# A change to a kernel

A Trainium2 kernel in raw Bass. Each change is traced through the code before it is run; then its result is given, and at the end why.

## The inputs

From the reference program:

~~~python
kernel_name = 'mk_prb_d1_jaxref_r8_6bd542'
~~~

The reference program's inputs, by name, type and shape:

~~~text
L0_attn_x: float32 [8, 512, 128]
L0_attn_delta: float32 [128, 2, 1]
L0_attn_alpha: float32 [128, 2, 1]
L0_attn_beta: float32 [128, 2, 1]
L0_attn_gamma: float32 [128, 2]
L0_attn_omega: float32 [128]
L0_ffn_Wg: float32 [4, 128, 4]
L0_ffn_bg: float32 [4, 4]
L0_ffn_W1: float32 [4, 128, 512]
L0_ffn_b1: float32 [4, 512]
L0_ffn_W2: float32 [4, 512, 128]
L0_ffn_b2: float32 [4, 128]
~~~

## The kernel

This version passes the check below. Parts that the changes do not touch are left out, as marked.

~~~python
from contextlib import ExitStack
from collections import namedtuple
import concourse.bass as bass
from concourse import mybir
F32 = mybir.dt.float32
F32R = mybir.dt.float32r
BF16 = mybir.dt.bfloat16
I32 = mybir.dt.int32
ALU = mybir.AluOpType
ACT = mybir.ActivationFunctionType
AX_X = mybir.AxisListType.X
P = 128
E = 4
R = 4
FC = 4
BLK = 512
HALF = 256
TILES = 4
GROUPS = 2
NB = 4
NT = NB * TILES
GT = NB * BLK
# ... lines 23 to 29 left out
TR = 4
RW = 133
ID_COL = 128
GATE_COL = 129
LN_EPS = 1e-05
# ... lines 35 to 51 stand in the diff
    for p, (g, r) in enumerate(PHASES):
        first.append(len(jobs))
        if p == 0:
            jobs += [Job(p, g, "D", i, i // E, i % E, BLK, i) for i in range(NB * E)]
        else:
            for turn, name in enumerate(LAST_JOBS if p == LAST else SORTED_JOBS):
                full, i = name[0] == "F", int(name[1])
                jobs.append(Job(p, g, name[0], i, i // 2 if full else None, None, BLK if full else HALF, turn))
    return jobs, first
JOBS, FIRST = job_list()
DENSE = FIRST[1]
NJ = len(JOBS)
STEPS = FC * NJ
# ... lines 65 to 90 stand in the diff
ACT_LATER = 4
DVE_LATER = 3
# ... lines 93 to 99 stand in the diff
S_TURN = {("N", 0): 0} | {name: n + 1 for n, name in enumerate(S_AT)}
L_AT = {name: place + 2 for name, place in S_AT.items() if name[0] in "NP"}
# ... lines 102 to 110 stand in the diff
        if gate.key[:-1] == name[:-1] and gate.key[-1] <= name[-1] < gate.key[-1] + gate.nb:
            return n
# ... lines 113 to 121 stand in the diff
for _p in SORT_GATE:
    MISC += [(RANK_AT[_p], 1, "ranks", _p), (RANK_AT[_p] + 3, 0, "places", _p), (ORDER_AT[_p], 1, "order", _p),
             (ORDER_AT[_p] + 3, 0, "pick", _p), (JOBS_AT[_p], 1, "jobs", _p), (JOBS_AT[_p] + 3, 0, "table", _p)]
# ... lines 125 to 136 stand in the diff
FIRST_NUMBER = 9
IN_TURN = (0, 1, 6, 7, 2, 3, 4, 5)
TABLE_STEPS = 7
def ema_and_routed_ffn_kernel(nc, x, delta, alpha, beta, gamma, omega, Wg, bg, W1, b1, W2, b2, out):
    B, T, H = x.shape
    F = W1.shape[2]
    N = delta.shape[1]
    EMA_SCALE = (1.0 / N) ** 0.5
    ROWS = E * FC + E + 1
    assert (B, T, H, F, N) == (GROUPS * NB, BLK, P, FC * P, 2)
# ... lines 147 to 149 left out
    with ExitStack() as ctx:
        def sb(name, shape, dt=F32):
            return ctx.enter_context(nc.sbuf_tensor(name, shape, dt))
        def ps(name, shape):
            return ctx.enter_context(nc.psum_tensor(name, shape, F32))
        def sem(name):
            return ctx.enter_context(nc.semaphore(name))
        x_tok = sb("x_tok", [P, B * TILES, H])
        xn_T = sb("xn_T", [P, B * T])
        state = [sb(f"state{g}", [P, GT]) for g in range(GROUPS)]
        cur_hi = [sb(f"cur_hi{g}", [P, GT], F32R) for g in range(GROUPS)]
        cur_lo = [sb(f"cur_lo{g}", [P, GT], F32R) for g in range(GROUPS)]
# ... lines 162 to 179 left out
        weighted = sb("weighted", [P, TR, BLK])
# ... lines 181 to 205 left out
        ident_i = [sb(f"ident_i{g}", [P, NT], I32) for g in range(GROUPS)]
# ... lines 207 to 220 left out
        bn = sb("bn", [P, B * TILES, 6])
        mv = sb("mv", [P, B * TILES, 2])
        var_eps = sb("var_eps", [P, B * TILES])
        half_bits = sb("half_bits", [P, B * TILES], I32)
        newton = sb("newton", [P, B * TILES])
        rstd = sb("rstd", [P, B * TILES])
        ema_in = sb("ema_in", [P, 4, N])
        ema_e = sb("ema_e", [P, 2, N])
        ema_s = sb("ema_s", [P, 2, N])
        ema_pa = sb("ema_pa", [P, N])
# ... lines 231 to 242 stand in the diff
        spare = ps("spare", [P, BLK])
        misc = ps("misc", [P, BLK])
        logit_ps = [misc[:, g * NT * 2 * E:(g + 1) * NT * 2 * E].rearrange("p (t s e) -> p t s e", s=2, e=E)
                    for g in range(GROUPS)]
        rank_ps = misc[:, 256:256 + CLASSES * NT]
# ... lines 248 to 251 left out
        omega_col = cols[:, E * FC + E:ROWS]
# ... lines 253 to 261 left out
        job_b_in = [sem(f"job_b_in{n}") for n in range(WR)]
        gate_bc_in = [sem(f"gate_bc_in{n}") for n in range(GR)]
        gate_rows_out = sem("gate_rows_out")
        zero_gate_out = sem("zero_gate_out")
# ... lines 266 to 272 stand in the diff
        consts = sem("consts")
        table_consts = sem("table_consts")
        row_consts = sem("row_consts")
        stats = sem("stats")
# ... lines 277 to 286 left out
        ema_chain = sem("ema_chain")
        q_ready = sem("q_ready")
# ... lines 289 to 297 left out
        spare_full = sem("spare_full")
        spare_free = sem("spare_free")
# ... lines 300 to 320 left out
        ema_step = sem("ema_step")
        pre_tanh_done = sem("pre_tanh_done")
        def wait(eng, s, value):
            if value > 0:
                eng.wait_ge(s, value)
        def block_cols(b):
            return slice(b * BLK, (b + 1) * BLK)
        def tiles_of(b, nb=1):
            return slice(b * TILES, (b + nb) * TILES)
# ... lines 330 to 351 left out
        def _(sp):
# ... lines 353 to 355 left out
            sp.dma_start(x_tok[:, 0:TILES, :], x_v[:, 0]).then_inc(x_in[0], 16)
            load_w2(0)
            sp.dma_start(x_tok[:, tiles_of(1), :], x_v[:, 1]).then_inc(x_in[1], 16)
            for e in range(1, E):
                sp.dma_start(w1_raw[:, e], W1[e]).then_inc(w1_in[e], 16)
                load_w2(e)
            sp.wait_ge(side_in, 48)
# ... lines 363 to 370 left out
            def job_weights(j):
                job = JOBS[j]
                n = (j - DENSE) % WR
                if j == FIRST[job.p]:
                    sp.wait_ge(table_ready, 3 * job.p)
                k = job.i if job.kind == "F" else 8 + job.i
                e = from_table(job.p, k, E - 1)
                if j == DENSE:
                    sp.wait_ge(w_lo, 2 * E)
                    sp.wait_ge(b_ready, 2)
                if j >= DENSE + WR:
                    sp.wait_ge(z_full, FC * (j - WR + 1))
# ... lines 383 to 385 left out
                if j >= DENSE + WR:
                    sp.wait_ge(y_full, j - WR + 1)
                sp.dma_start(w_job[:, n, 2 * F:4 * F].bitcast(F32),
                             w_all[:, bass.ds(e, 1), 2 * F:4 * F].rearrange("p o f -> p (o f)").bitcast(F32)
                             ).then_inc(job_w2_in[n], 16)
                if j >= DENSE + WR:
                    sp.wait_ge(combined, j - WR + 1)
                sp.dma_start(b_job[:, n, :], b_all[:, bass.ds(e, 1), :].rearrange("p o f -> p (o f)")
                             ).then_inc(job_b_in[n], 16)
            def gates_out(name):
                n = G_EVENTS.index(name)
                b0, nb = (name[2], 1) if name[1] == 0 else (0, NB)
                sp.wait_ge(spare_free, T_TURN[name] + 1)
                for b in range(b0, b0 + nb):
                    k = (b - b0) * TILES
                    sp.dma_start(gate_rows[PHASES[name[1]][0]][b * E * BLK:(b + 1) * E * BLK]
                                 .rearrange("(e t p) -> t e p", e=E, p=P),
                                 gate_T[k:k + TILES, :].rearrange("t (e p) -> t e p", e=E)).then_inc(gate_rows_out, 16)
                sp.wait_ge(gate_rows_out, 16 * gate_stores(n))
            def broadcast_gate(j):
                job = JOBS[j]
                wait(sp, combined, j - GR + 1)
                if job.kind == "D":
                    start = (job.b * E + job.e) * BLK
                elif job.kind == "F":
                    start = from_table(job.p, 23 + job.i, ZERO_GATE - BLK)
                else:
                    start = from_table(job.p, 18 + job.i, ZERO_GATE)
# ... lines 414 to 425 stand in the diff
                    job_weights(j)
                if j > 0:
                    job = JOBS[j - 1]
                    if job.kind == "D" and job.e == 0:
                        gates_out(("G", 0, job.b))
                    if job.kind == "F" and job.i == 0:
# ... lines 432 to 438 stand in the diff
            pool.memset(ident[:], 0.0).then_inc(consts, 1)
            pool.wait_ge(consts, 1)
            pool.affine_select(out=ident[:], in_=ident[:], compare_op=ALU.not_equal, fill=1.0, base=0,
                               pattern=[[-1, P]], channel_multiplier=1).then_inc(consts, 1)
            pool.dma_start(wg_raw[:], Wg.rearrange("r h e -> h r e")).then_inc(gate_in, 16)
            pool.dma_start(bg_bc[:].rearrange("p r e -> p (r e)"),
                           bg.rearrange("r e -> (r e)").partition_broadcast(P)).then_inc(gate_in, 16)
            pool.dma_start(ema_in[:, 2, :], beta.rearrange("d n o -> d (n o)")).then_inc(ema_out_in, 16)
            pool.dma_start(ema_in[:, 3, :], gamma).then_inc(ema_out_in, 16)
            pool.memset(lower[:], 0.0).then_inc(consts, 1)
# ... lines 449 to 455 stand in the diff
                lo = w_all[:, e, 2 * F * second + F:2 * F * (second + 1)]
                if hi_here:
                    pool.wait_ge(raw_in[e], 16)
                    pool.tensor_copy(hi, raw[:, e]).then_inc(w_hi, 1)
# ... lines 460 to 464 left out
            def row_parts():
                pool.wait_ge(w_lo, 2 * E)
                for g in range(GROUPS):
                    pool.iota(ident_i[g][:], pattern=[[P, NT]], base=g * GT, channel_multiplier=1
# ... lines 469 to 471 left out
                    pool.tensor_copy(rows[g][:, :, ID_COL:ID_COL + 1].rearrange("p t o -> p (t o)"),
                                     ident_i[g][:]).then_inc(row_consts, 1)
            def sort_consts():
# ... lines 475 to 486 left out
                pool.tensor_scalar(number_f[:], ident[0:BHE, 0:BHE], float(FIRST_NUMBER), 1.0, ALU.mult,
                                   ALU.add).then_inc(table_consts, 1)
                pool.wait_ge(table_consts, 8)
                pool.tensor_tensor(number_m[:], number_f[:], before_f[0:BHE, 0:BHE], ALU.add).then_inc(table_consts, 1)
# ... lines 491 to 495 left out
            def job_consts():
# ... lines 497 to 509 left out
                count_up(unit[:, :, :, :, 2], [[8, NB], [1, 2], [2, E]], -ZERO_GATE // HALF)
                count_up(job_part("number"), [[0, BHE], [1, EXTRAS]], FIRST_NUMBER)
                pool.memset(job_part("coef"), 0.0).then_inc(table_consts, 1)
                count_up(gate_row[:].rearrange("o (b i) -> o b i", i=2), [[E * BLK, NB], [0, 2]], 0)
# ... lines 514 to 518 left out
                for c, pair in enumerate(PAIRS):
                    for i, e in enumerate(pair):
# ... lines 521 to 524 left out
                pool.wait_ge(table_consts, 47)
                pool.tensor_copy(every_4th[:], number_f[:, 0:2 * NB]).then_inc(table_consts, 1)
                pool.dma_start(job_c_dram.rearrange("(o p) w -> o p w", o=1), job_c_row).then_inc(job_c_out, 16)
            def job_units():
                pool.wait_ge(job_c_out, 16)
# ... lines 530 to 542 stand in the diff
                    n = b * TILES + t
                    ins = pool.tensor_scalar(rows[b // NB][:, n % NT, 0:H], x_tok[:, n, :], mv[:, n, 0:1],
                                             rstd[:, n:n + 1], ALU.subtract, ALU.mult)
                ins.then_inc(xn_ready, 1)
            def state_copy(b):
                pool.wait_ge(spare_free, T_TURN["N", b] + 1)
                pool.tensor_copy(state[0][:, block_cols(b)], xn_T[:, block_cols(b)]).then_inc(state_copied, 1)
            def split_lo(name):
                g, b = where(name)
                src = xn_T[:, name[1] * BLK:(name[1] + 1) * BLK] if name[0] == "N" else state[g][:, block_cols(b)]
                pool.wait_ge(cur_hi_ready, S_TURN[name] + 1)
                pool.tensor_tensor(cur_lo[g][:, block_cols(b)], src, cur_hi[g][:, block_cols(b)].bitcast(F32),
                                   ALU.subtract).then_inc(cur_ready, 1)
            half_at = pool.alloc_register("half_at")
            def add(j):
                job = JOBS[j]
                if job.kind == "X":
# ... lines 560 to 562 left out
                    cols_at = bass.ds(pool.snap(half_at, min_val=0, max_val=GT - HALF), HALF)
# ... lines 564 to 566 left out
                wait(pool, added, j)
                if job.kind == "D":
                    pool.wait_ge(state_copied, job.b + 1)
                pool.tensor_tensor(state[job.g][:, cols_at], state[job.g][:, cols_at], weighted[:, j % TR, 0:job.n],
                                   ALU.add).then_inc(added, 1)
            def scatter(p, t):
                g = PHASES[p][0]
                if t == 0:
                    pool.wait_ge(position_ready, p)
                    pool.wait_ge(gate_ready, SORT_GATE[p] + 1)
# ... lines 577 to 579 left out
                    else:
                        pool.wait_ge(spare_free, T_TURN["P", p - 2, NB - 1] + 1)
                pool.indirect_dma_start(sorted_rows[g], bass.IndirectOffsetOnAxis(ap=position_i[g][:, t:t + 1], axis=0),
                                        rows[g][:, t, :], None).then_inc(scattered, 16)
            def load_sorted(p):
                g = PHASES[p][0]
                pool.wait_ge(scattered, 16 * NT * p)
                for b in range(NB):
                    pool.dma_start(rows[g][:, tiles_of(b), :],
                                   sorted_rows[g][b * BLK:(b + 1) * BLK].rearrange("(t p) w -> p t w", p=P)
                                   ).then_inc(row_in[b], 16)
            def gather(p, t):
                g = PHASES[p][0]
                if t == 0:
# ... lines 594 to 600 stand in the diff
                for t in range(b * TILES, (b + 1) * TILES):
                    pool.indirect_dma_start(out_rows[0:(g + 1) * GT], bass.IndirectOffsetOnAxis(ap=ident_i[g][:, t:t + 1], axis=0),
                                            x_tok[:, g * NT + t, :], None).then_inc(out_done, 16)
            state_copy(0)
            row_parts()
            for b in (4, 5, 6, 7):
                ln_apply(b)
            for s in range(STEPS):
# ... lines 609 to 616 stand in the diff
                    sort_consts()
                if s == 9:
                    ln_apply(3)
                if s == 15:
                    job_consts()
                if s == 24:
                    job_units()
                for name, when in S_AT.items():
                    if when == s:
                        if name[0] == "N" and name[1] < NB:
                            state_copy(name[1])
# ... lines 628 to 640 stand in the diff
                            finish(p, b)
            add(NJ - 1)
            for b in range(NB):
                if T_AT["P", LAST, b] + DVE_LATER + 1 >= STEPS:
                    finish(LAST, b)
            pool.wait_ge(out_done, 16 * B * TILES)
        @block.scalar
        def _(act):
            act.dma_start(w1_raw[:, 0], W1[0]).then_inc(w1_in[0], 16)
            for n, v in enumerate((delta, alpha)):
                act.dma_start(ema_in[:, n, :], v.rearrange("d n o -> d (n o)")).then_inc(ema_coef_in, 16)
            act.dma_start(side[0:E * FC, :], b1.rearrange("e (c p) -> (e c) p", p=P)).then_inc(side_in, 16)
            act.dma_start(side[E * FC:E * FC + E, :], b2).then_inc(side_in, 16)
            act.dma_start(side[E * FC + E:ROWS, :], omega.rearrange("(o p) -> o p", o=1)).then_inc(side_in, 16)
# ... lines 655 to 659 left out
            def from_spare(name):
                act.wait_ge(spare_full, T_TURN[name] + 1)
                if name == ("N", 0):
                    act.wait_ge(cur_ready, 1)
                g, b = where(name)
                if name[0] == "N":
                    dst = xn_T[:, name[1] * BLK:(name[1] + 1) * BLK]
                    src = spare[:]
                elif name[0] == "I":
                    if name == ("I", 1, 0):
                        act.wait_ge(job_c_out, 16)
                    dst, src = state[g][:, block_cols(b)], spare[:]
                elif name[0] == "G":
                    n = G_EVENTS.index(name)
                    wait(act, gate_rows_out, 16 * gate_stores(n - 1))
                    nt = TILES if name[1] == 0 else NT
                    dst, src = gate_T[0:nt, :], spare[0:nt, :]
                else:
                    dst = rows[g][:, tiles_of(b), 0:H]
                    src = spare[:].rearrange("p (t h) -> p t h", h=H)
                nc.scalar.copy(dst, src).then_inc(spare_free, 1)
# ... lines 681 to 683 left out
            act.wait_ge(consts, 2)
# ... lines 685 to 688 left out
            from_spare(("N", 0))
            act.wait_ge(cols_ready, 1)
            nc.scalar.copy(b_all[:, :, 0:FC], cols[:, 0:E * FC].rearrange("p (e c) -> p e c", c=FC)).then_inc(b_ready, 1)
            nc.scalar.copy(b_all[:, :, FC:FC + 1].rearrange("p e o -> p (e o)"),
                           cols[:, E * FC:E * FC + E]).then_inc(b_ready, 1)
            act.wait_ge(b_ready, 2)
            def gate_tanh_of(n):
                gate = GATES[n]
                act.wait_ge(gate_arg_done, n + 1)
# ... lines 698 to 704 stand in the diff
                    job = JOBS[j]
                    zs = z[:, s % ZR, 0:job.n]
                    if c == 0 and job.kind != "D":
                        act.wait_ge(job_b_in[slot(job)], 16 * uses(j))
                    bias = b_all[:, job.e, c:c + 1] if job.kind == "D" else b_job[:, slot(job), c:c + 1]
# ... lines 710 to 712 left out
                        act.wait_ge(gelu_done, s + 1)
                        nc.scalar.copy(h_hi[:, s % ZR, 0:job.n], zs).then_inc(hi_act, 1)
                    if s == 0:
                        gate_tanh_of(0)
                    for name, when in T_AT.items():
                        if by_act(name) and name != ("N", 0) and when + ACT_LATER == s:
                            from_spare(name)
# ... lines 720 to 728 stand in the diff
                n0 = b * TILES
                for t in range(n0, n0 + TILES):
                    ins = dve.bn_stats(bn[:, t, :], x_tok[:, t, :])
                ins.then_inc(stats, 1)
                dve.wait_ge(stats, 2 * IN_TURN[b] + 1)
                for t in range(n0, n0 + TILES):
                    ins = dve.bn_aggr(mv[:, t, :], bn[:, t, :])
                ins.then_inc(stats, 1)
            def ln_rsqrt(k, b0, nb):
                here = tiles_of(b0, nb)
                n0 = RSQRT_STEPS * k
                dve.wait_ge(stats, 2 * (IN_TURN[b0] + nb))
                dve.tensor_scalar(var_eps[:, here], mv[:, here, 1], LN_EPS, None, ALU.add).then_inc(rstd_step, 1)
# ... lines 742 to 745 left out
                dve.tensor_scalar(rstd[:, here].bitcast(I32), half_bits[:, here], -1.0, float(RSQRT_MAGIC),
                                  ALU.mult, ALU.add).then_inc(rstd_step, 1)
                for i in range(NEWTON):
                    n = n0 + 3 + 3 * i
                    dve.wait_ge(rstd_step, n)
                    dve.scalar_tensor_tensor(out=newton[:, here], in0=rstd[:, here], scalar=-0.5, in1=rstd[:, here],
                                             op0=ALU.mult, op1=ALU.mult).then_inc(rstd_step, 1)
                    dve.wait_ge(rstd_step, n + 1)
                    dve.tensor_tensor(newton[:, here], newton[:, here], var_eps[:, here],
                                      ALU.mult).then_inc(rstd_step, 1)
                    dve.wait_ge(rstd_step, n + 2)
                    dve.scalar_tensor_tensor(out=rstd[:, here], in0=newton[:, here], scalar=1.5, in1=rstd[:, here],
                                             op0=ALU.add, op1=ALU.mult).then_inc(rstd_step, 1)
# ... lines 759 to 773 left out
            dve.wait_ge(spare_full, 1)
            dve.tensor_copy(cur_hi[0][:, 0:BLK], spare[:]).then_inc(cur_hi_ready, 1)
# ... lines 776 to 782 left out
            dve.wait_ge(consts, 4)
            def ema_coefficients():
                dve.wait_ge(ema_exp, 1)
                dve.wait_ge(ema_out_in, 32)
                dve.tensor_scalar(ema_s[:], ema_e[:], 1.0, None, ALU.add).then_inc(ema_chain, 1)
                dve.wait_ge(ema_chain, 1)
                dve.reciprocal(ema_e[:], ema_s[:]).then_inc(ema_chain, 1)
                dve.wait_ge(ema_chain, 2)
                dve.tensor_tensor(ema_pa[:], ema_e[:, 0, :], ema_e[:, 1, :], ALU.mult).then_inc(ema_chain, 1)
                dve.wait_ge(ema_chain, 3)
                dve.tensor_scalar(ema_q[:], ema_pa[:], -1.0, 1.0, ALU.mult, ALU.add).then_inc(q_ready, 1)
                dve.tensor_tensor(ema_c[:, 0, :], ema_e[:, 0, :], ema_in[:, 2, :], ALU.mult).then_inc(ema_chain, 1)
                dve.tensor_scalar(ema_c[:, 1, :], ema_in[:, 3, :], EMA_SCALE, 0.5, ALU.mult,
                                  ALU.mult).then_inc(ema_chain, 1)
                dve.wait_ge(ema_chain, 5)
                dve.tensor_tensor(ema_c[:, 2, :], ema_c[:, 0, :], ema_c[:, 1, :], ALU.mult).then_inc(ema_chain, 1)
                dve.wait_ge(cols_ready, 1)
                dve.tensor_scalar(omega_half[:], omega_col, 0.5, None, ALU.mult).then_inc(ema_chain, 1)
            def misc_written(kind, key):
                for other, done in (("logits", logits_full), ("ranks", rank_full), ("order", order_full), ("jobs", jobs_full)):
                    wait(dve, done, misc_before(kind, key, other))
            def gates(n, part):
# ... lines 805 to 810 left out
                if part == 0:
                    misc_written("gates", n)
                    bias = bg_bc[:, r:r + 1, :].broadcast_to([P, nt, E])
                    dve.tensor_tensor(lg[:, here, :], logit_ps[g][:, here, 0, :], bias, ALU.add).then_inc(gate_step, 1)
                    dve.wait_ge(gate_step, g0 + 1)
                    dve.tensor_tensor(lg[:, here, :], logit_ps[g][:, here, 1, :], lg[:, here, :],
                                      ALU.add).then_inc(logits_taken, 1)
                if part == 1:
# ... lines 819 to 823 left out
                    dve.tensor_tensor(ties[:, here], ties[:, here], lower[:].unsqueeze(1).broadcast_to([P, nt, E, E]),
                                      ALU.mult).then_inc(gate_step, 1)
                if part == 2:
                    dve.wait_ge(gate_step, g0 + 5)
                    dve.tensor_tensor(beats[:, here], beats[:, here], ties[:, here], ALU.add).then_inc(gate_step, 1)
                    dve.wait_ge(gate_step, g0 + 6)
                    dve.tensor_reduce(rank[:, here, :], beats[:, here], AX_X, ALU.add).then_inc(gate_step, 1)
# ... lines 831 to 834 left out
                    dve.tensor_scalar(half_sel[:, here, :], rank[:, here, :], 2.0, 0.5, ALU.is_lt,
                                      ALU.mult).then_inc(gate_step, 1)
                if part == 3:
                    dve.wait_ge(gate_step, g0 + 9)
                    dve.tensor_tensor(below_sel[:, here, :], below[:, here, :], half_sel[:, here, :],
                                      ALU.mult).then_inc(gate_step, 1)
                    dve.wait_ge(gate_step, g0 + 10)
                    dve.tensor_reduce(gap[:, here], below_sel[:, here, :], AX_X, ALU.add).then_inc(gap_done, 1)
# ... lines 843 to 846 left out
            def gate_weights(n):
# ... lines 848 to 852 left out
                dve.scalar_tensor_tensor(out=rows[g][:, here, GATE_COL:GATE_COL + E], in0=gate_tanh[:, here, :],
                                         scalar=1.0, in1=half_sel[:, here, :], op0=ALU.add,
                                         op1=ALU.mult).then_inc(gate_ready, 1)
            def classes(n):
# ... lines 857 to 860 left out
                dve.scalar_tensor_tensor(out=member[:, 0:3, here], in0=chosen(0, 1).broadcast_to([P, 3, nt]), scalar=4.0,
                                         in1=chosen(1, 4), op0=ALU.mult, op1=ALU.mult).then_inc(class_step, 1)
                dve.scalar_tensor_tensor(out=member[:, 3:5, here], in0=chosen(3, 4).broadcast_to([P, 2, nt]), scalar=4.0,
                                         in1=chosen(1, 3), op0=ALU.mult, op1=ALU.mult).then_inc(class_step, 1)
                dve.scalar_tensor_tensor(out=member[:, 5:6, here], in0=chosen(1, 2), scalar=4.0,
                                         in1=chosen(2, 3), op0=ALU.mult, op1=ALU.mult).then_inc(class_step, 1)
            def count_members(p):
# ... lines 868 to 870 left out
                dve.tensor_tensor_scan(so_far[:].rearrange("p c t -> p (c t)"), restart[:].rearrange("p c t -> p (c t)"),
                                       member[:].rearrange("p c t -> p (c t)"), 0.0, ALU.mult,
                                       ALU.add).then_inc(member_ready, 1)
            def positions(p, part):
                n0 = 4 * (p - 1)
                if part == 0:
                    misc_written("places", p)
                    dve.tensor_tensor_scan(ends[:], six[:], total_ps, 0.0, ALU.mult, ALU.add).then_inc(rank_step, 1)
# ... lines 879 to 881 left out
                    dve.tensor_tensor(place[:], rank_ps.rearrange("p (c t) -> p c t", c=CLASSES),
                                      starts[:].unsqueeze(2).broadcast_to([P, CLASSES, NT]),
                                      ALU.add).then_inc(rank_taken, 1)
                if part == 1:
                    dve.wait_ge(rank_taken, p)
                    dve.tensor_tensor(place[:], place[:], member[:], ALU.mult).then_inc(rank_step, 1)
                    dve.wait_ge(rank_step, n0 + 3)
                    dve.tensor_reduce(position[:], place[:].rearrange("p c t -> p t c"), AX_X,
                                      ALU.add).then_inc(rank_step, 1)
                    dve.wait_ge(rank_step, n0 + 4)
                    dve.tensor_copy(position_i[PHASES[p][0]][:], position[:]).then_inc(position_ready, 1)
            def job_part(name):
                return job_c[:, JC[name][0]:JC[name][1]].rearrange("p (k c) -> p k c", c=CLASSES)
            def table(p, part):
                n0 = TABLE_STEPS * (p - 1)
                if part == 0:
# ... lines 898 to 904 left out
                    dve.tensor_tensor(in_a[:], in_a[:], in_b[:], ALU.mult).then_inc(table_step, 1)
                    dve.wait_ge(table_step, n0 + 3)
                    dve.tensor_tensor(in_a[:], in_a[:], job_part("coef"), ALU.mult).then_inc(table_step, 1)
                if part == 1:
                    dve.wait_ge(table_step, n0 + 4)
                    wait(dve, jobs_full, p - 1)
# ... lines 911 to 913 left out
                if part == 2:
                    misc_written("pick", p)
                    dve.tensor_tensor(pick[:], job_c[:, JC["number"][0]:JC["number"][1]],
                                      order_ps.broadcast_to([BHE, EXTRAS]), ALU.is_equal).then_inc(picked, 1)
                if part == 3:
# ... lines 919 to 921 left out
                    dve.tensor_scalar(here[:, 13:18], jobs_ps[:, 13:18], float(HALF), None, ALU.mult).then_inc(table_ready, 1)
                    dve.tensor_scalar(here[:, 18:23], jobs_ps[:, 18:23], float(HALF), float(ZERO_GATE), ALU.mult,
                                      ALU.add).then_inc(table_ready, 1)
                    dve.scalar_tensor_tensor(out=here[:, 23:31], in0=jobs_ps[:, 0:8], scalar=float(BLK), in1=gate_row[:],
                                             op0=ALU.mult, op1=ALU.add).then_inc(table_ready, 1)
            def idents(p):
                g = PHASES[p][0]
                for b in range(NB):
                    dve.wait_ge(row_in[b], 16 * p)
                dve.tensor_copy(ident_i[g][:], rows[g][:, :, ID_COL:ID_COL + 1].rearrange("p t o -> p (t o)")
                                ).then_inc(ident_ready, 1)
            def split_hi(name):
                g, b = where(name)
                src = xn_T[:, name[1] * BLK:(name[1] + 1) * BLK] if name[0] == "N" else state[g][:, block_cols(b)]
                if name[0] == "P":
                    dve.wait_ge(added, block_done(name[1], b))
                else:
                    dve.wait_ge(spare_free, T_TURN[name] + 1)
                dve.tensor_copy(cur_hi[g][:, block_cols(b)], src).then_inc(cur_hi_ready, 1)
            def combine(j):
                job = JOBS[j]
                b2_col = b_all[:, job.e, FC:FC + 1] if job.kind == "D" else b_job[:, slot(job), FC:FC + 1]
                if j == 0:
                    dve.wait_ge(b_ready, 2)
                if job.kind != "D":
                    dve.wait_ge(job_b_in[slot(job)], 16 * uses(j))
                dve.wait_ge(y_full, j + 1)
                dve.wait_ge(gate_bc_in[j % GR], 16 * (j // GR + 1))
                wait(dve, added, j + 1 - TR)
# ... lines 951 to 989 stand in the diff
                gates(0, part)
            for s in range(STEPS):
                j, c = divmod(s, FC)
                job = JOBS[j]
# ... lines 994 to 1022 left out
                    ln_rsqrt(3, 2, 2)
                for name, when in S_AT.items():
                    if when == s:
                        split_hi(name)
                for n, gate in enumerate(GATES):
# ... lines 1028 to 1058 stand in the diff
                    add_rows(LAST, b)
        @block.tensor
        def _(pe):
            pe.wait_ge(consts, 2)
            def warm_up(count):
                for _ in range(count):
                    pe.transpose(z[:, ZR - 1, 0:P], ident[:], ident[:])
            def to_spare(name):
                turn = T_TURN[name]
                wait(pe, spare_free, turn)
                if name == ("N", 1):
                    pe.wait_ge(cur_ready, 1)
                if name[0] == "N":
# ... lines 1072 to 1076 left out
                    src = [rows[g][:, b * TILES + t, 0:H] for t in range(TILES)]
                elif name[0] == "P":
                    g, b = where(name)
                    pe.wait_ge(added, block_done(name[1], b))
                    src = [state[g][:, b * BLK + t * P:b * BLK + (t + 1) * P] for t in range(TILES)]
                elif name[0] == "I":
                    g, b = where(name)
                    pe.wait_ge(row_in[b], 16 * name[1])
                    src = [rows[g][:, b * TILES + t, 0:H] for t in range(TILES)]
                elif name[0] == "G":
                    g, b = where(name)
                    if name[1] == 0:
                        pe.wait_ge(gate_ready, (1, 2, 4, 5)[b])
                        here = tiles_of(b)
                    else:
                        for k in range(NB):
                            pe.wait_ge(row_in[k], 16 * name[1])
                        here = tiles_of(0, NB)
# ... lines 1095 to 1102 stand in the diff
            def misc_read(kind, key):
                for other, done, times in (("gates", logits_taken, 1), ("places", rank_taken, 1), ("pick", picked, 1),
                                           ("table", table_ready, 3)):
                    wait(pe, done, times * misc_before(kind, key, other))
            def logits(name):
# ... lines 1108 to 1114 left out
                w = wg_split[:, GATES[n].r, :, :].rearrange("p s e -> p (s e)")
                for t in range(TILES):
                    here = slice(b * BLK + t * P, b * BLK + (t + 1) * P)
                    dst = logit_ps[g][:, b * TILES + t].rearrange("p s e -> p (s e)")
# ... lines 1119 to 1121 left out
            def ranks(p):
# ... lines 1123 to 1126 left out
                pe.matmul(total_ps, ones_m[:], so_far[:, :, NT - 1:NT].rearrange("p c o -> p (c o)"), start=True,
# ... lines 1128 to 1148 left out
            def up(s):
                j, c = divmod(s, FC)
                job = JOBS[j]
                if c == 0:
                    if job.kind == "D" and job.e == 0:
                        pe.wait_ge(cur_ready, S_TURN["N", job.b] + 1)
                    if job.kind == "F":
                        pe.wait_ge(cur_ready, S_TURN["I", job.p, job.b] + 1)
                    if job.kind == "X":
                        pe.wait_ge(cur_ready, S_TURN["I", job.p, NB - 1] + 1)
# ... lines 1159 to 1168 left out
            def down(s):
                j, c = divmod(s, FC)
                job = JOBS[j]
                if c == 0:
# ... lines 1173 to 1176 left out
                    wait(pe, combined, j + 1 - YR)
# ... lines 1178 to 1217 left out
def kernel(**inputs):
# ... lines 1219 to 1224 left out
    for name in _INS:
        a = _np.ascontiguousarray(inputs[name])
        arrays[f"in_{name}_dram"] = a
        args.append(nc.dram_tensor(f"in_{name}_dram", a.shape, _mybir.dt.from_np(a.dtype), kind="ExternalInput").ap())
    for i, (shape, dtype) in enumerate(_OUTS):
        dt = _mybir.dt.from_np(_np.dtype(dtype))
        args.append(nc.dram_tensor(f"out_{i}_dram", shape, dt, kind="ExternalOutput").ap())
# ... lines 1232 to 1235 left out
~~~

## The check

Each version is built for the chip and then run in the instruction-level simulator with its race detector on. The run must end, and the outputs must be finite and agree with the reference within bounds. A version can fail by a data race, a semaphore race, a deadlock, NaN or inf, wrong values, a read of memory that it has not written, or a refusal by the build. The simulator fills memory that was never written with NaN and refuses most reads of bytes that still belong to an earlier tile.

## Change 1, to the kernel above

~~~diff
--- before.py
+++ after.py
@@ -35,17 +35,16 @@
 RSQRT_MAGIC = 0x5F3759DF
 NEWTON = 3
 RSQRT_STEPS = 3 + 3 * NEWTON
-EMA_STEPS = 7
+EMA_STEPS = 6
 GATE_STEPS = 10
 CLASS_STEPS = 3
-CH = 256
 ZERO_GATE = NB * E * BLK
 PHASES = [(0, 0), (1, 0), (0, 1), (1, 1), (0, 2), (1, 2), (0, 3), (1, 3)]
 LAST = len(PHASES) - 1
 FINAL_PHASES = (LAST - 1, LAST)
 PAIRS = [(0, 1), (0, 2), (0, 3), (1, 3), (2, 3), (1, 2)]
-SORTED_JOBS = "F0 F1 F2 X0 X1 F3 X2 X3 X4 F4 F5 F6 F7".split()
-LAST_JOBS = "F0 F1 X0 X1 X2 X3 X4 F2 F3 F4 F5 F6 F7".split()
+SORTED_JOBS = "F0 F1 F2 F3 X0 X1 F4 X2 X3 X4 F5 F6 F7".split()
+LAST_JOBS = "F0 F1 F2 F3 X0 X1 X2 X3 X4 F4 F5 F6 F7".split()
 Job = namedtuple("Job", "p g kind i b e n turn")
 def job_list():
     jobs, first = [], []
@@ -65,26 +64,33 @@
 def block_done(p, b):
     return 1 + max(j for j, job in enumerate(JOBS) if job.p == p and (job.kind == "X" or job.b == b))
 def hi_on_dve(s):
-    return False
+    return JOBS[s // FC].kind == "X" and s % FC == 3
 def ph(p, n):
     return FC * FIRST[p] + n if p <= LAST else STEPS + n
 T_AT = {("N", 0): -4, ("N", 1): 1, ("N", 4): 5, ("N", 5): 7, ("N", 6): 10, ("N", 7): 13, ("N", 2): 16, ("N", 3): 26,
-        ("G", 0, 0): 3, ("G", 0, 1): 15, ("G", 0, 2): 30, ("G", 0, 3): 42,
+        ("G", 0, 0): 3, ("G", 0, 1): 15, ("G", 0, 2): 33, ("G", 0, 3): 42,
         ("P", 0, 0): 18, ("P", 0, 1): 34, ("P", 0, 2): 50, ("P", 0, 3): ph(1, 2)}
 for _b in range(NB):
     T_AT["I", 1, _b] = (55, 57, 60, 62)[_b]
 T_AT["G", 1, 0] = 56
 for _p in range(1, LAST + 1):
     for _b in range(NB):
-        T_AT["P", _p, _b] = ph(_p, (38, 40, 46, 54)[_b])
+        T_AT["P", _p, _b] = ph(_p, (41, 43, 50, 54)[_b])
         if _p < LAST:
-            T_AT["I", _p + 1, _b] = ph(_p, (42, 45, 48, 50)[_b])
+            T_AT["I", _p + 1, _b] = ph(_p, (47, 52, 56, 59)[_b])
     if _p < LAST:
-        T_AT["G", _p + 1, 0] = ph(_p, 43)
+        T_AT["G", _p + 1, 0] = ph(_p, 48)
 for _b in range(NB):
-    T_AT["P", LAST, _b] = ph(LAST, (31, 38, 46, 52)[_b])
-for _c in range(16):
-    T_AT["A", _c] = ph(1 + _c // 3, (9, 30, 52)[_c % 3])
+    T_AT["P", LAST, _b] = ph(LAST, (38, 40, 46, 52)[_b])
+EMA_PHASE = (1, 2, 3, 4, 5, 6, 7, 7)
+EMA_AT = {b: [ph(EMA_PHASE[b], n) for n in (24, 25, 27, 30, 34, 37)] for b in range(GROUPS * NB)}
+EMA_TANH_AT = {b: ph(EMA_PHASE[b], 37) for b in EMA_AT}
+for _b in EMA_AT:
+    T_AT["A", _b] = ph(EMA_PHASE[_b], 37)
+EMA_AT[6] = [ph(LAST, n) for n in (0, 1, 2, 3, 4, 7)]
+EMA_AT[7] = [ph(LAST, n) for n in (6, 8, 9, 11, 13, 17)]
+EMA_TANH_AT |= {6: ph(LAST, 7), 7: ph(LAST, 17)}
+T_AT |= {("A", 6): ph(LAST, 8), ("A", 7): ph(LAST, 17)}
 T_AT = dict(sorted(T_AT.items(), key=lambda kv: kv[1]))
 T_TURN = {name: n for n, name in enumerate(T_AT)}
 G_EVENTS = [name for name in T_AT if name[0] == "G"]
@@ -93,7 +99,7 @@
 S_AT = {}
 for _name, _at in T_AT.items():
     if _name[0] in "NI" and _name != ("N", 0):
-        S_AT[_name] = _at + 5
+        S_AT[_name] = _at + 4
     elif _name[0] == "P" and _name[1] not in FINAL_PHASES:
         S_AT[_name] = _at + 2
 S_AT = dict(sorted(S_AT.items(), key=lambda kv: kv[1]))
@@ -102,9 +108,9 @@
 L_AT = dict(sorted(L_AT.items(), key=lambda kv: kv[1]))
 Gate = namedtuple("Gate", "key g r b0 nb start")
 GATES = [Gate(("N", 0), 0, 0, 0, 1, None), Gate(("N", 1), 0, 0, 1, 1, 11), Gate(("N", 4), 1, 0, 0, 4, 23),
-         Gate(("N", 2), 0, 0, 2, 1, 27), Gate(("N", 3), 0, 0, 3, 1, 36)]
+         Gate(("N", 2), 0, 0, 2, 1, 29), Gate(("N", 3), 0, 0, 3, 1, 36)]
 for _p in range(LAST - 1):
-    GATES.append(Gate(("P", _p, 0), PHASES[_p][0], PHASES[_p][1] + 1, 0, 4, ph(_p + 1, 9)))
+    GATES.append(Gate(("P", _p, 0), PHASES[_p][0], PHASES[_p][1] + 1, 0, 4, ph(_p + 1, 7)))
 G_TURN = {gate.key: n for n, gate in enumerate(GATES)}
 def gate_of(name):
     for n, gate in enumerate(GATES):
@@ -113,9 +119,9 @@
     raise KeyError(name)
 SORT_GATE = {p: G_TURN["N", 4] if p == 1 else G_TURN["P", p - 2, 0] for p in range(1, LAST + 1)}
 GROUP_GATES = list(SORT_GATE.values())
-RANK_AT = {p: GATES[SORT_GATE[p]].start + 6 for p in SORT_GATE}
-ORDER_AT = {p: ph(p - 1, 36) for p in SORT_GATE}
-JOBS_AT = {p: ph(p - 1, 39) for p in SORT_GATE}
+RANK_AT = {p: GATES[SORT_GATE[p]].start + 3 for p in SORT_GATE}
+ORDER_AT = {p: ph(p - 1, 40 if p == 1 else 20) for p in SORT_GATE}
+JOBS_AT = {p: ORDER_AT[p] + 3 for p in SORT_GATE}
 MISC = [(-4, 1, "logits", ("N", 0)), (-3, 0, "gates", 0)]
 MISC += [(place, 1, "logits", name) for name, place in L_AT.items()]
 MISC += [(gate.start, 0, "gates", n) for n, gate in enumerate(GATES) if n > 0]
@@ -125,12 +131,10 @@
 MISC = [(kind, key) for _, _, kind, key in sorted(MISC, key=lambda entry: entry[:2])]
 def misc_before(kind, key, other):
     return sum(k == other for k, _ in MISC[:MISC.index((kind, key))])
-EMA_AT = [(0, 2, 5, 6, 7, 9), (20, 21, 22, 23, 26, 29), (44, 45, 46, 47, 49, 51)]
-EMA_TANH_AT = (9, 28, 51)
-SCATTER_AT = {p: RANK_AT[p] + 5 for p in SORT_GATE}
-SCATTERS_A_STEP = 2
-LOAD_AT = {p: SCATTER_AT[p] + 9 for p in SORT_GATE}
-GATHER_AT = {LAST - 1: ph(LAST - 1, 0), LAST: ph(LAST, 4)}
+SCATTER_AT = {p: [ph(p - 1, n) for n in (14, 15, 17, 19, 21, 23, 24, 25, 27, 29, 31, 33, 35, 37, 39, 41)] for p in SORT_GATE}
+SCATTER_AT[1] = [31 + n + n // 3 for n in range(NT)]
+LOAD_AT = {p: SCATTER_AT[p][-1] + 1 for p in SORT_GATE}
+GATHER_AT = {LAST - 1: [ph(LAST - 1, 1 + n // 2) for n in range(NT)], LAST: [ph(LAST, 24 + n) for n in range(NT)]}
 JC = {"hi": (0, 18), "lo": (18, 36), "coef": (36, 54), "unit": (54, 57), "number": (57, 62)}
 JCW = 62
 BHE = NB * 2 * E
@@ -231,12 +235,11 @@
         ema_q = sb("ema_q", [P, N])
         ema_c = sb("ema_c", [P, 3, N])
         omega_half = sb("omega_half", [P, 1])
-        q_tab = sb("q_tab", [P, N, 1 + CH])
-        zeros = sb("zeros", [P, 1 + CH])
-        ema = sb("ema", [P, N, 1 + CH])
-        pre = sb("pre", [P, CH])
-        pre_tanh = sb("pre_tanh", [P, CH])
-        attn = sb("attn", [P, 2, CH])
+        zeros = weighted[0:1, TR - 1, 0:HALF]
+        ema = sb("ema", [P, N, T])
+        pre = sb("pre", [P, T])
+        pre_tanh = sb("pre_tanh", [P, T])
+        attn = sb("attn", [P, T])
         warm = sb("warm", [P, 1])
         z = ps("z", [P, ZR, BLK])
         y = ps("y", [P, YR, BLK])
@@ -266,7 +269,7 @@
         scattered = sem("scattered")
         row_in = [sem(f"row_in{b}") for b in range(NB)]
         x_stored = [sem(f"x_stored{g}") for g in range(GROUPS)]
-        x_gathered = sem("x_gathered")
+        x_gathered = [sem(f"x_gathered{b}") for b in range(NB)]
         job_c_out = sem("job_c_out")
         job_c_in = sem("job_c_in")
         out_done = sem("out_done")
@@ -414,12 +417,12 @@
                 src = gate_rows[job.g][start:start + BLK] if job.kind == "D" else gate_rows[job.g][bass.ds(start, job.n)]
                 sp.dma_start(gate_bc[:, j % GR, 0:job.n], src.partition_broadcast(P)).then_inc(gate_bc_in[j % GR], 16)
             def store_x(b):
-                sp.wait_ge(spare_free, T_TURN["A", 2 * b + 1] + 1)
+                sp.wait_ge(spare_free, T_TURN["A", b] + 1)
                 sp.dma_start(out_v[b], x_tok[:, tiles_of(b), :]).then_inc(x_stored[b // NB], 16)
             sp.wait_ge(consts, 5)
             for g in range(GROUPS):
                 sp.dma_start(gate_rows[g][ZERO_GATE:ZERO_GATE + HALF].rearrange("(o f) -> o f", o=1),
-                             zeros[0:1, 0:HALF]).then_inc(zero_gate_out, 16)
+                             zeros).then_inc(zero_gate_out, 16)
             sp.wait_ge(zero_gate_out, 32)
             for j in range(NJ + 1):
                 if DENSE <= j < NJ:
@@ -432,7 +435,7 @@
                         gates_out(("G", job.p, 0))
                     broadcast_gate(j - 1)
                 for b in range(B):
-                    if j == T_AT["A", 2 * b + 1] // FC + 3:
+                    if j == T_AT["A", b] // FC + 3:
                         store_x(b)
         @block.gpsimd
         def _(pool):
@@ -449,7 +452,7 @@
             pool.wait_ge(consts, 3)
             pool.affine_select(out=lower[:], in_=lower[:], compare_op=ALU.is_ge, fill=1.0, base=0,
                                pattern=[[-1, E], [1, E]], channel_multiplier=0).then_inc(consts, 1)
-            pool.memset(zeros[:], 0.0).then_inc(consts, 1)
+            pool.memset(zeros, 0.0).then_inc(consts, 1)
             def split_weights(e, second, hi_here):
                 raw, raw_in = (w2_raw, w2_in) if second else (w1_raw, w1_in)
                 hi = w_all[:, e, 2 * F * second:2 * F * second + F]
@@ -530,13 +533,6 @@
                 pool.dma_start(job_c[:], job_c_dram).then_inc(job_c_in, 16)
                 pool.wait_ge(job_c_in, 16)
                 pool.tensor_copy(units[:], job_c[:, JC["unit"][0]:JC["unit"][1]]).then_inc(table_consts, 1)
-            def scan_multiplier():
-                pool.wait_ge(consts, 5)
-                pool.wait_ge(q_ready, 1)
-                for n in range(N):
-                    pool.tensor_scalar(q_tab[:, n, :], zeros[:], ema_q[:, n:n + 1], None, ALU.add).then_inc(consts, 1)
-                pool.wait_ge(consts, 5 + N)
-                pool.memset(q_tab[:, :, 0:1], 0.0).then_inc(q_ready, 1)
             def ln_apply(b):
                 pool.wait_ge(rstd_step, RSQRT_STEPS * (3 if b >= 4 else 4))
                 for t in range(TILES):
@@ -594,7 +590,7 @@
                     pool.wait_ge(ident_ready, p - FINAL_PHASES[0] + 1)
                     pool.wait_ge(x_stored[g], 16 * NB)
                 pool.indirect_dma_start(x_tok[:, g * NT + t, :], None, out_rows[0:(g + 1) * GT],
-                                        bass.IndirectOffsetOnAxis(ap=ident_i[g][:, t:t + 1], axis=0)).then_inc(x_gathered, 16)
+                                        bass.IndirectOffsetOnAxis(ap=ident_i[g][:, t:t + 1], axis=0)).then_inc(x_gathered[t // TILES], 16)
             def finish(p, b):
                 g = PHASES[p][0]
                 pool.wait_ge(spare_free, T_TURN["P", p, b] + 1)
@@ -609,8 +605,6 @@
                 j, c = divmod(s, FC)
                 if c == 2 and j > 0:
                     add(j - 1)
-                if s == 4:
-                    scan_multiplier()
                 if s == 5:
                     ln_apply(2)
                 if s == 6:
@@ -628,13 +622,13 @@
                         split_lo(name)
                 for p in SORT_GATE:
                     for t in range(NT):
-                        if SCATTER_AT[p] + t // SCATTERS_A_STEP == s:
+                        if SCATTER_AT[p][t] == s:
                             scatter(p, t)
                     if LOAD_AT[p] == s:
                         load_sorted(p)
                 for p in FINAL_PHASES:
                     for t in range(NT):
-                        if GATHER_AT[p] + t // SCATTERS_A_STEP == s:
+                        if GATHER_AT[p][t] == s:
                             gather(p, t)
                     for b in range(NB):
                         if T_AT["P", p, b] + DVE_LATER + 1 == s:
@@ -698,7 +692,7 @@
                 nc.scalar.activation(gate_tanh[:, tiles_of(gate.b0, gate.nb), :],
                                      gate_arg[:, tiles_of(gate.b0, gate.nb), :], ACT.Tanh).then_inc(tanh_done, 1)
             def attention_tanh(c):
-                act.wait_ge(ema_step, EMA_STEPS * (c + 1))
+                act.wait_ge(ema_step, EMA_STEPS * c + 5)
                 nc.scalar.activation(pre_tanh[:], pre[:], ACT.Tanh).then_inc(pre_tanh_done, 1)
             for s in range(STEPS):
                     j, c = divmod(s, FC)
@@ -720,9 +714,9 @@
                     for n, gate in enumerate(GATES):
                         if n > 0 and gate.start + 5 == s:
                             gate_tanh_of(n)
-                    for chunk in range(16):
-                        if ph(1 + chunk // 3, EMA_TANH_AT[chunk % 3]) == s:
-                            attention_tanh(chunk)
+                    for batch, when in EMA_TANH_AT.items():
+                        if when == s:
+                            attention_tanh(batch)
         @block.vector
         def _(dve):
             def ln_stats(b):
@@ -951,39 +945,38 @@
                 dve.scalar_tensor_tensor(out=weighted[:, j % TR, 0:job.n], in0=y[:, j % YR, 0:job.n], scalar=b2_col,
                                          in1=gate_bc[:, j % GR, 0:job.n], op0=ALU.add,
                                          op1=ALU.mult).then_inc(combined, 1)
-            dve.memset(ema[:, :, 0:1], 0.0).then_inc(ema_step, 1)
             def attention(c, part):
-                s0 = EMA_STEPS * c + 1
-                chunk = slice(c * CH, (c + 1) * CH)
-                half = slice(c % 2, c % 2 + CH)
+                s0 = EMA_STEPS * c
+                here = xn_T[:, c * BLK:(c + 1) * BLK]
                 if part in (0, 1):
-                    dve.wait_ge(q_ready, 2)
-                    dve.wait_ge(ema_step, s0)
-                    dve.tensor_tensor_scan(ema[:, part, 1:1 + CH], q_tab[:, part, half], xn_T[:, chunk],
-                                           ema[:, part, 0:1], ALU.mult, ALU.add).then_inc(ema_step, 1)
+                    if c == 0:
+                        dve.wait_ge(q_ready, 1)
+                    wait(dve, ema_step, s0)
+                    dve.tensor_tensor_scan(ema[:, part, :], ema_q[:, part:part + 1].broadcast_to([P, T]), here, 0.0,
+                                           ALU.mult, ALU.add).then_inc(ema_step, 1)
                 if part == 2:
-                    dve.tensor_scalar(pre[:], xn_T[:, chunk], omega_half[:], None, ALU.mult).then_inc(ema_step, 1)
-                    dve.wait_ge(ema_step, s0 + 2)
-                    dve.tensor_copy(ema[:, :, 0:1], ema[:, :, CH:CH + 1]).then_inc(ema_step, 1)
+                    if c == 0:
+                        dve.wait_ge(ema_chain, 7)
+                    dve.tensor_scalar(pre[:], here, omega_half[:], None, ALU.mult).then_inc(ema_step, 1)
                 if part in (3, 4):
                     n = part - 3
-                    dve.wait_ge(ema_step, s0 + 4 + n)
-                    dve.scalar_tensor_tensor(out=pre[:], in0=ema[:, n, 1:1 + CH], scalar=ema_c[:, 2, n:n + 1],
-                                             in1=pre[:], op0=ALU.mult, op1=ALU.add).then_inc(ema_step, 1)
+                    dve.wait_ge(ema_step, s0 + 3 + n)
+                    dve.scalar_tensor_tensor(out=pre[:], in0=ema[:, n, :], scalar=ema_c[:, 2, n:n + 1], in1=pre[:],
+                                             op0=ALU.mult, op1=ALU.add).then_inc(ema_step, 1)
                 if part == 5:
                     dve.wait_ge(pre_tanh_done, c + 1)
-                    if c >= 2:
-                        dve.wait_ge(spare_full, T_TURN["A", c - 2] + 1)
-                    dve.scalar_tensor_tensor(out=attn[:, c % 2, :], in0=pre_tanh[:], scalar=1.0, in1=pre[:],
+                    if c >= 1:
+                        dve.wait_ge(spare_full, T_TURN["A", c - 1] + 1)
+                    dve.scalar_tensor_tensor(out=attn[:], in0=pre_tanh[:], scalar=1.0, in1=pre[:],
                                              op0=ALU.add, op1=ALU.mult).then_inc(ema_step, 1)
             def add_attention(c):
                 dve.wait_ge(spare_full, T_TURN["A", c] + 1)
-                x_here = x_tok[:, 2 * c:2 * c + 2, :].rearrange("p t h -> p (t h)")
-                dve.tensor_tensor(x_here, spare[:, 0:CH], x_here, ALU.add).then_inc(spare_free, 1)
+                x_here = x_tok[:, tiles_of(c), :].rearrange("p t h -> p (t h)")
+                dve.tensor_tensor(x_here, spare[:], x_here, ALU.add).then_inc(spare_free, 1)
             def add_rows(p, b):
                 g = PHASES[p][0]
                 dve.wait_ge(spare_full, T_TURN["P", p, b] + 1)
-                dve.wait_ge(x_gathered, 16 * NT * (p - FINAL_PHASES[0] + 1))
+                dve.wait_ge(x_gathered[b], 16 * TILES * (p - FINAL_PHASES[0] + 1))
                 here = x_tok[:, g * NT + b * TILES:g * NT + (b + 1) * TILES, :].rearrange("p t h -> p (t h)")
                 dve.tensor_tensor(here, spare[:], here, ALU.add).then_inc(spare_free, 1)
             for part in range(4):
@@ -1028,31 +1021,31 @@
                     for part in range(4):
                         if n > 0 and gate.start + part == s:
                             gates(n, part)
-                    if n > 0 and gate.start + 5 == s:
+                    if n > 0 and gate.start + 4 == s:
                         gate_weights(n)
                         if n in GROUP_GATES:
                             classes(n)
                 for p in SORT_GATE:
-                    if RANK_AT[p] == s:
+                    if RANK_AT[p] + 1 == s:
                         count_members(p)
                     for part in range(2):
-                        if RANK_AT[p] + 3 + part == s:
+                        if RANK_AT[p] + 3 == s:
                             positions(p, part)
-                    for part, when in enumerate((ORDER_AT[p] - 1, ORDER_AT[p], ORDER_AT[p] + 3, JOBS_AT[p] + 3)):
+                    for part, when in enumerate((ORDER_AT[p] - 2, ORDER_AT[p], ORDER_AT[p] + 3, JOBS_AT[p] + 3)):
                         if when == s:
                             table(p, part)
                 for p in FINAL_PHASES:
-                    if GATHER_AT[p] - 1 == s:
+                    if GATHER_AT[p][0] - 1 == s:
                         idents(p)
                     for b in range(NB):
                         if T_AT["P", p, b] + DVE_LATER == s:
                             add_rows(p, b)
-                for chunk in range(16):
-                    for part in range(6):
-                        if ph(1 + chunk // 3, EMA_AT[chunk % 3][part]) == s:
-                            attention(chunk, part)
-                    if T_AT["A", chunk] + DVE_LATER == s:
-                        add_attention(chunk)
+                for batch, steps in EMA_AT.items():
+                    for part, when in enumerate(steps):
+                        if when == s:
+                            attention(batch, part)
+                    if T_AT["A", batch] + DVE_LATER == s:
+                        add_attention(batch)
             combine(NJ - 1)
             for b in range(NB):
                 if T_AT["P", LAST, b] + DVE_LATER >= STEPS:
@@ -1095,8 +1088,8 @@
                     src = [rows[g][:, here, GATE_COL + e:GATE_COL + e + 1].rearrange("p t o -> p (t o)") for e in range(E)]
                 else:
                     chunk = name[1]
-                    pe.wait_ge(ema_step, EMA_STEPS * (chunk + 1) + 1)
-                    src = [attn[:, chunk % 2, t * P:(t + 1) * P] for t in range(CH // P)]
+                    pe.wait_ge(ema_step, EMA_STEPS * (chunk + 1))
+                    src = [attn[:, t * P:(t + 1) * P] for t in range(TILES)]
                 for t, part in enumerate(src):
                     ins = pe.transpose(spare[0:part.shape[1], t * P:(t + 1) * P], part, ident[:])
                 ins.then_inc(spare_full, 1)
~~~

### Trace

1. The diff, hunk by hunk.
 - Constants: `EMA_STEPS` goes from 7 to 6, `CH` goes, and both job orders change.
 - Schedules: `hi_on_dve` becomes true for c == 3 of X jobs. `T_AT` moves, and the "A" events drop from 16 half-batches to 8 batches. `EMA_AT` and `EMA_TANH_AT` become dicts per batch, with batches 6 and 7 overridden.
 - Sort schedules: `S_AT` is +4, and gate starts, `RANK_AT`, `ORDER_AT`, `JOBS_AT`, `SCATTER_AT`, `LOAD_AT` and `GATHER_AT` move.
 - Buffers: `q_tab` goes; `zeros` becomes a view of `weighted[0:1, TR - 1, 0:HALF]`; `ema`, `pre`, `pre_tanh` and `attn` become T wide; `attn` has one slot.
 - Semaphores: `x_gathered` becomes four.
 - SP: `store_x` is keyed by batch, and the zero store reads the new view.
 - Pool: the memset takes the new view, `scan_multiplier` goes, and scatter and gather steps come from lists.
 - ACT: the tanh wait becomes `EMA_STEPS * c + 5`.
 - DVE: the memset that incremented `ema_step` goes. `attention`, `add_attention` and `add_rows` are rewritten, `gate_weights` comes one step earlier, and the rank and table offsets move.
 - PE: the "A" transpose reads four blocks of `attn`.

2. `zeros` over `weighted`. Could `combine(3)`, which writes slot 3, collide with the zero stores? The Pool memset raises `consts` to 5, SP waits for 5, stores twice and runs `sp.wait_ge(zero_gate_out, 32)`. Every `broadcast_gate` follows on SP. `combine(3)` waits for `gate_bc_in[j % GR]`, which only those later DMAs raise. The memset and both reads therefore precede the write.

3. Removed waits. `scan_multiplier` held `consts` waits for 5 and 5 + N and the second `q_ready` increment. The printed users of `consts` wait for at most 5: ident gives 1 and 2, lower gives 3 and 4, zeros gives 5. `q_ready` now reaches 1, from DVE's own `ema_q` write, and batch 0 waits for 1. `ema_chain` counts 1, 2, 3, then 4 and 5, then 6 for `ema_c[:, 2, :]` and 7 for `omega_half`; the new wait for 7 therefore covers both operands.

4. The scan operand. `ema_q[:, part:part+1].broadcast_to([P, T])` is a stride-0 source in SBUF beginning at partition 0, as does `here`; the two inputs share a quadrant. A whole batch starts from 0.0, so the old zeroed first column is not needed. `here` is 512 columns, which matches `ema[:, part, :]`.

5. Count of `ema_step` for batch c, with s0 = 6c. Parts 0 and 1 add two, part 2 adds one, parts 3 and 4 add two, part 5 adds one: six. Part 3 waits for s0 + 3 (both scans and `pre`). Part 4 waits for s0 + 4. The tanh waits for 6c + 5. The transpose waits for 6(c + 1). For batch 0 these are 3, 4, 5 and 6, and all are met in issue order. The counts fit provided that all parts of one batch are issued before part 0 of the next.

6. Is that proviso kept by the schedule? Batches 0 to 5 sit in phases 1 to 6 at offsets 24, 25, 27, 30, 34, 37, one batch per phase. A middle trip, batch 3: part 5 at ph(4, 37), before batch 4's part 0 at ph(5, 24). Parts 0 wait for 0 (skipped by `wait`), 6, 12, 18, 24, 30, and each value has been reached by an earlier part 5 on the same queue.

7. The last two batches are overridden:
 `EMA_AT[6] = [ph(LAST, n) for n in (0, 1, 2, 3, 4, 7)]`
 `EMA_AT[7] = [ph(LAST, n) for n in (6, 8, 9, 11, 13, 17)]`
 Part 0 of batch 7 is issued at ph(LAST, 6) and part 5 of batch 6 at ph(LAST, 7). Both are DVE instructions, issued by the same `for s in range(STEPS)` loop, in increasing s.
 At step ph(LAST, 6), `attention(7, 0)` has s0 = 6 * 7 = 42 and runs `wait(dve, ema_step, s0)`, that is, wait for 42. Issued so far: 36 from batches 0 to 5, then parts 0 to 4 of batch 6 at offsets 0, 1, 2, 3, 4, giving 41.

8. Can anything else supply the 42nd increment? The printed increments of `ema_step` are all inside `attention`, on DVE. The initial memset that gave one extra is removed. ACT's tanh raises `pre_tanh_done` instead. The 42nd is `attention(6, 5)`, which lies behind the wait on the same queue. The Trainium skill's account of the engines gives each its own instruction stream, and VectorE's queue as strict FIFO, so the later instruction cannot pass the blocked wait. DVE stops for ever at that point.

9. Did the old code allow such an overlap? Its scan waited for `s0 = EMA_STEPS * c + 1` and its three chunks per phase ended at 9, 29 and 51, before the next began at 20, 44 and the next phase's 0. The crossing of 6 and 7 is new.

10. What follows: DVE never issues `combine` for the later jobs of phase 7. `combined` stops, and Pool's final wait for `out_done` is never met.

11. Other places, briefly. `attn` has one slot: part 5 of batch c waits for `spare_full` of A event c - 1, so the transpose has finished reading. `pre` is rewritten by part 2 after part 0's wait for 6c, which includes the previous part 5, itself after the tanh.

12. `x_gathered[t // TILES]` gets 4 × 16 = 64 per phase and block, and `add_rows` waits for 64 and then 128. For the second value, phase LAST's gathers wait for `x_stored[1]`, whose batch-7 store depends on the blocked attention, another victim of the same stall.

13. `gate_weights` at start + 4 now precedes ACT's tanh at start + 5, with `ranks` near start + 3. The PE loop placing `ranks` against `up` is left out, so whether a second cycle exists there is not decided.

14. Ranking: the wait for 42 against 41 is certain on every schedule, since a single engine waits on its own later instruction. No race or illegal operand was found on the printed lines before it. The forecast is a hang in phase 7 on the vector queue.

Verdict before the run: it deadlocks (chance of passing: 3 in 100).

### Result

The version deadlocked.

~~~text
DeadlockException: Deadlock detected!
simulate(): machine quiescent with 17 timeline(s) still parked — deadlock:
  Core 0: DVE waits for an instruction of its own.
  Core 0: DVE is stuck at I-8984 (TensorScalarPtr, kernel.py:955): ema_step (Sem193) is 41 and must be >= 42. DVE I-8984 (TensorScalarPtr, kernel.py:955) would add 1, but DVE is stuck at it; 6 more instructions would add to it.
  Core
~~~

## Trying a fix

Steps 7 and 8 found it: DVE's `ema_step` at 41, needing 42, is batch 7's part 0. The six remaining adds are batch 6's part 5 and batch 7's parts 1 to 5. Start batch 7 at offset 7; loosening the wait would break later counts. The last line is cut.

~~~diff
--- before.py
+++ after.py
@@ -89,5 +89,5 @@
     T_AT["A", _b] = ph(EMA_PHASE[_b], 37)
 EMA_AT[6] = [ph(LAST, n) for n in (0, 1, 2, 3, 4, 7)]
-EMA_AT[7] = [ph(LAST, n) for n in (6, 8, 9, 11, 13, 17)]
+EMA_AT[7] = [ph(LAST, n) for n in (7, 8, 9, 11, 13, 17)]
 EMA_TANH_AT |= {6: ph(LAST, 7), 7: ph(LAST, 17)}
 T_AT |= {("A", 6): ph(LAST, 8), ("A", 7): ph(LAST, 17)}
~~~

At offset 7 the loop over `EMA_AT` visits batch 6 before batch 7, so its part 5 supplies 42 ahead of the wait, and all later counts hold. Part 5 meets the tanh at the same step, as in phases 1 to 6. The remaining risk is a hidden second fault, likely in the left-out PE loop around `ranks`, the tight spare events or the late gathers. Chance of passing: 85 in 100.

The patched version passed the check.

The run confirms that starting batch 7 at offset 7 is enough, and no second fault showed; it was not run on a chip. The patch cures the fault: both instructions now fall in one step, where the loop over `EMA_AT` issues batch 6 first. It gives up only the intended start of batch 7's scan one step ahead of batch 6's last part. No other printed entry has the same slip. The forecast's left-out PE loop was a guess, and it did no harm.

## Why change 1 failed

The deciding rule is the issue order in the code, together with the Trainium skill's statement that VectorE's queue is strict FIFO: an increment that stands behind a wait on the same queue cannot release it. A chip would hang on the same unsatisfiable wait (not run).

The earlier passing kernel also waited on a whole previous chunk, but its three chunks per phase did not overlap.

The trace in hindsight. The forecast was right, for the right cause. Step 7 decided it, and step 8 closed the way out by finding no other source of the increment.

Step 13 rested on left-out PE lines and stayed undecided. The patched version settles it: it keeps `gate_weights` at start + 4, the tanh at start + 5 and `RANK_AT` at start + 3, and it passes. There is no second cycle there.

To carry over. When a hand-written step table moves instructions that count on one semaphore, sort each engine's instructions by step, and within a step by the order in which the code issues them, and check that every increment a wait needs from that same engine is issued before it, above all for entries that override a regular pattern.
